# A change to a kernel

A Trainium2 kernel in raw Bass. Each change is traced through the code before it is run; then its result is given, and at the end why.

## The inputs

From the reference program:

~~~python
kernel_name = 'mk_perceiver_d2_seqx_r4_91a6d5'
~~~

The reference program's inputs, by name, type and shape:

~~~text
x: float32 [32, 64, 256]
ctx_1024: float32 [32, 1601, 256]
L0_xattn_W: float32 [256, 512]
L0_xattn_b: float32 [256]
L0_attn_Wq: float32 [256, 256]
L0_attn_bq: float32 [256]
L0_attn_Wk: float32 [256, 256]
L0_attn_bk: float32 [256]
L0_attn_Wv: float32 [256, 256]
L0_attn_bv: float32 [256]
L0_attn_Wo: float32 [256, 256]
L0_attn_bo: float32 [256]
L0_attn_slopes: float32 [16]
L0_ffn_w_gate: float32 [8, 256]
L0_ffn_w1: float32 [8, 256, 128]
L0_ffn_w2: float32 [8, 128, 256]
L0_ffn_w3: float32 [8, 256, 128]
L0_ffn_sw1: float32 [256, 256]
L0_ffn_sw2: float32 [256, 256]
L0_ffn_sw3: float32 [256, 256]
L0_ffn_expert_bias: float32 [8]
L1_xattn_Wq: float32 [256, 256]
L1_xattn_bq: float32 [256]
L1_xattn_Wk: float32 [256, 256]
L1_xattn_bk: float32 [256]
L1_xattn_Wv: float32 [256, 256]
L1_xattn_bv: float32 [256]
L1_xattn_Wo: float32 [256, 256]
L1_xattn_bo: float32 [256]
L1_attn_dw_w: float32 [256, 1, 4]
L1_attn_dw_b: float32 [256]
L1_attn_pw_w: float32 [256, 256]
L1_attn_pw_b: float32 [256]
L1_attn_conv_gamma: float32 [256]
L1_attn_gru_gamma: float32 [256]
L1_attn_ff_gamma: float32 [256]
L1_attn_w_hg: float32 [4, 64, 192]
L1_attn_w_out: float32 [4, 96, 64]
L1_attn_w_gate: float32 [256, 682]
L1_attn_w_value: float32 [256, 682]
L1_attn_w_ff_out: float32 [682, 256]
L1_ffn_w1: float32 [1024, 256]
L1_ffn_w2: float32 [256, 1024]
~~~

## The kernel

This version passes the check below. Parts that the changes do not touch are left out, as marked.

~~~python
from contextlib import ExitStack
import concourse.bass as bass
from concourse import mybir
F32 = mybir.dt.float32
BF16 = mybir.dt.bfloat16
F32R = mybir.dt.float32r
ACT = mybir.ActivationFunctionType
ALU = mybir.AluOpType
AX = mybir.AxisListType
P = 128
B, S, D = 32, 64, 256
KEYS = 1601
H, HD = 16, 16
C = D // P
NT = B * S // P
LN_EPS = 1e-5
KT = (KEYS + P - 1) // P
KF = KEYS // P
KR = KEYS - KF * P
KP = KT * P
NCH = (KEYS + 511) // 512
KCH = [(KEYS * n // NCH, KEYS * (n + 1) // NCH - KEYS * n // NCH) for n in range(NCH)]
NQ = len(KCH)
NTG = (KT + 3) // 4
VF = (KT + 1) // 2
STEPS = C * NQ
LEAD = 6
E, EH = 8, 128
DI = 96
FF = 682
FC = (FF + P - 1) // P
F1 = 1024
F1C = F1 // P
K = 4
W1 = HD + 1
MAGIC = 12582912.0
BIG = 3.0e38
RING = 8
# ... lines 39 to 64 stand in the diff
for _g in range(GROUPS):
    EX_M[10 + 4 * _g, "second"] = [("ex_turn", _g)]
    for _w in range(2):
        EX_M[11 + 4 * _g + 2 * _w, "first"] = [("ex_h0", 2 * _g + _w), ("ex_h1", 2 * _g + _w)]
        EX_M[11 + 4 * _g + 2 * _w, "second"] = [("ex_sum", 2 * _g + _w)]
L1_X = {(5, "B"): "conv_in", (6, "B"): "pw", (7, "B"): "gru_in", (7, "D"): "hg0", (8, "B"): "hg1", (10, "B"): "gow",
        (11, "B"): "ff_in", (11, "D"): "ff0", (12, "B"): "ff1", (12, "D"): "ff2", (13, "B"): "fow", (14, "B"): "xq",
        (15, "B"): "up0", (17, "B"): "hq", (17, "D"): "down"}
WEIGHTS = {"l0_xa": ["xa_w1", "xa_w2"], "l0_qk": ["wq", "wk"], "l0_v": ["wv"], "l0_wo": ["wo"], "l0_sw13": ["sw1", "sw3"],
           "l0_sw2": ["sw2"], "query": ["q"], "pw": ["pw"], "hg0": ["hg0"], "hg1": ["hg1"], "gow": ["gow"], "ff0": ["fg0", "fv0"],
           "ff1": ["fg1", "fv1"], "ff2": ["fg2", "fv2"], "fow": ["fo0", "fo1", "fo2"], "out": ["out0", "out1"],
           "up0": ["u0"], "up": ["u1"], "down": ["d0", "d1"], "ex_out": [f"w2_{n}" for n in range(E // 2)]}
class Chain:
    def __init__(self, eng, sem, n=0):
        self.eng, self.sem, self.n = eng, sem, n
    def __call__(self, ins):
        self.n += 1
        ins.then_inc(self.sem, 1)
    def wait(self):
        self.eng.wait_ge(self.sem, self.n)
    def go(self, ins):
        self(ins)
# ... lines 87 to 104 left out
def second_layer(b, k):
    for t in (b // 2 - 2, b // 2 - 1):
        q = STEPS * (b - 2 * t - 2) + k
        if 0 <= t < NT and q < L1_END:
            yield t, q
def first_layer(b, k):
    for i in range(NT):
        q = STEPS * b + k - L0_START[i]
        if 0 <= q < L0_END:
            yield i, q
def routing(b, k):
    for g in range(GROUPS):
        n = STEPS * b + k - ROUTE_AT[g]
# ... lines 118 to 121 left out
def query_place(b):
# ... lines 123 to 125 left out
    return (t, QUERIES_AT) if b >= 0 and b % 2 == 0 and t < NT else (None, 0)
def pieces(b, k, half):
    for what in (FIRST, SECOND)[half == "second"][k]:
        batch = b if what in OWN else b + 1
        if 0 <= batch < B and b >= -1:
            yield batch, *what
    if half == "first":
        for t, q in second_layer(b, k):
            if q == 15:
                yield t, "up", 1, 0
    for i, q in first_layer(b, k):
        for kind in L0_M.get((q, half), ()):
            yield i, kind, 0, 0
    for kind, n in EX_M.get((experts(b, k), half), ()):
        yield n, kind, 0, 0
def x_fills(b, k, place):
    t, at = query_place(b)
    if t is not None:
        if (k, place) == ((at + 1, "B") if t else (0, "D")):
            yield "query_in", t
        if (k, place) == ((at + 2, "D") if t else (1, "D")):
            yield "query", t
    for t, q in second_layer(b, k):
        if (q, place) in L1_X:
            yield L1_X[q, place], t
    if place == "A":
        if k == 3 and 0 <= b < B:
            yield "max1", b
# ... lines 154 to 162 stand in the diff
def weight_passes(b, k):
    for kind, at in (("wsum", WABS_AT), ("wround", WROUND_AT)):
        n = STEPS * b + k - at
        if 0 <= n < 8:
            yield kind, n
SLOTS = [(n // STEPS, n % STEPS) for n in range(FIRST_CYCLE, STEPS * B + L1_END)]
NUMBER, XNUMBER, USE, USES = {}, {}, {}, []
def count_all():
    def use(what, kind, cycle):
        names = [f"w13_{2 * what[0] + n}" for n in range(2)] if kind == "ex_table" else WEIGHTS.get(kind, ())
        for n, name in enumerate(names):
            USE[what, n] = len(USES)
            USES.append((what, cycle, name))
    def count(what, number, kind, cycle):
        number[what] = len(number)
        use(what, kind, cycle)
    for b, k in SLOTS:
        cycle = STEPS * b + k
        for what in x_fills(b, k, "A"):
            count(what, XNUMBER, what[0], cycle)
        for what in pieces(b, k, "first"):
# ... lines 184 to 187 left out
        for what in pieces(b, k, "second"):
# ... lines 189 to 191 left out
        for kind, n in weight_passes(b, k):
# ... lines 193 to 203 left out
def splits(b, k, late):
    g = STEPS * b + k - late
    for piece, at in enumerate((-1, 0, 1, 3)):
        n, rest = divmod(g - at, STEPS)
        if rest == 0 and 0 <= n + 1 < B:
            yield n + 1, piece
def sums(b, k):
    for j in range(1, 2 * NT):
        for c in range(C):
            if STEPS * b + k == (SUM_AT[j] - 2 + 2 * c if j > 1 else SUM_AT[j]):
                yield j, c
def max_step(b, k):
    s = STEPS * b + k + LEAD
    return s if 0 <= s < STEPS * B else None
def full(t):
    return t[tuple(slice(None) for _ in t.shape)]
def program(nc, d, out):
    with ExitStack() as ctx:
        sp = Space(nc, ctx)
        x = sp.sb("x", [P, NT, D])
# ... lines 224 to 248 left out
        stats, mv, rstd = sp.sb("stats", [P, 6]), sp.sb("mv", [P, 2]), sp.sb("rstd", [P, 1])
        first, y, rb = sp.sb("first", [P, D]), sp.sb("y", [P, D]), sp.sb("rb", [P, D])
# ... lines 251 to 269 left out
        stats0, mv0, rstd0 = sp.sb("stats0", [P, 6]), sp.sb("mv0", [P, 2]), sp.sb("rstd0", [P, 1])
# ... lines 271 to 280 left out
        logits = sp.sb("logits", [P, NT, E])
        ebias, below, upto = sp.sb("ebias", [P, E]), sp.sb("below", [P, E, E]), sp.sb("upto", [P, E, E])
        pair = sp.sb("pair", [P, NT, 2])
# ... lines 284 to 289 left out
        chosen = [sp.sb(f"chosen{s}", [P, NT, E]) for s in range(2)]
        weight = [sp.sb(f"weight{s}", [P, NT]) for s in range(2)]
# ... lines 292 to 321 left out
        (prep, var_ready, rstd_ready, sq_ready, rs_ready, rb_ready, biased, cv_ready, tanh_ready, a_ready, z_ready, h_ready,
         tf_ready, ff_ready, joined, gs_ready, xq_ready, hq_ready, x_done, stored) = (sp.sem(n) for n in (
             "prep", "var_ready", "rstd_ready", "sq_ready", "rs_ready", "rb_ready", "biased", "cv_ready", "tanh_ready", "a_ready",
# ... lines 325 to 330 left out
        (prep0, var0, rstd0_ready, norm0, biased0, half0, strips0, shifted0, exp0, p0_ready, O0_ready, th0_ready, first_kept, l0_done) = (
            sp.sem(n) for n in ("prep0", "var0", "rstd0_ready", "norm0", "biased0", "half0", "strips0", "shifted0", "exp0", "p0_ready",
# ... lines 333 to 349 left out
        def x_is_used(eng, *what):
            eng.wait_ge(x_used, XNUMBER[what] + 1)
# ... lines 352 to 355 left out
        with nc.Block() as block:
            @block.sync
            def _(sync):
                def whole(t, src, sem):
                    sync.dma_start(full(t), src).then_inc(sem, 16)
                def stream(u):
# ... lines 362 to 371 left out
                    if name in STREAM:
                        sync.dma_start(flat, d["ws"][:, STREAM.index(name), :]).then_inc(ring_landed[u % RING], 16)
                    else:
                        n = ("u0", "u1", "d0", "d1").index(name)
# ... lines 376 to 380 left out
                def load_sum(j, c):
                    sync.dma_start(summed[:, :], d["ctx"][2 * L0_TILE[j // 2] + j % 2, c]).then_inc(sum_landed, 16)
# ... lines 383 to 385 left out
                t0 = L0_TILE[0]
# ... lines 387 to 412 left out
                sync.dma_start(x[:, t0 + 1:NT, :], xs[:, t0 + 1:NT, :]).then_inc(x_in, 16)
                for b, k in SLOTS:
                    g = STEPS * b + k
                    for j in range(2, 2 * NT):
                        for c in range(C):
                            if g == SUM_AT[j] - 4 + 3 * c:
# ... lines 419 to 426 left out
                    if k == 5 and b >= -1 and b + 2 < B:
# ... lines 428 to 444 left out
                    for t, q in second_layer(b, k):
                        if q == L1_END - 1 and g + 1 < STEPS * B:
                            store(t)
                    while issued < len(USES) and USES[issued][1] <= g + 2 and USES[issued - RING][1] <= g:
                        stream(issued)
                        issued += 1
                for t in range(NT):
                    if STEPS * (2 * t + 2) + L1_END >= STEPS * B:
                        store(t)
                sync.wait_ge(stored, 16 * NT)
            @block.gpsimd
            def _(pool):
                pool.memset(raw[:, :, KEYS:KP], 0.0)
                pool.memset(neg_half[:, :], -0.5)
                pool.memset(ones[:, :], 1.0).then_inc(zeroed, 1)
                own = Chain(pool, pool_self)
                def inverse_deviation(mv_, rstd_, ready):
                    own.go(pool.tensor_scalar(rstd_[:, :], mv_[:, 1:2], LN_EPS, None, ALU.add))
                    pool.tensor_tensor(rstd_[:, :], rstd_[:, :], neg_half[:, :], ALU.pow).then_inc(ready, 1)
                def low_part(n, piece):
                    lo, hi, _ = PIECES[piece]
                    at = slice(lo * P, hi * P)
                    pool.wait_ge(high_ready, len(PIECES) * n + piece + 1)
                    for c in range(C):
# ... lines 469 to 489 stand in the diff
                    if not 0 <= b < B:
                        return
                    x_is_used(pool, "query", b // 2)
                    if b >= 2:
                        pool.wait_ge(bd_free, b - 1)
                    q = qT[:, :, (b % 2) * S:(b % 2 + 1) * S]
                    pool.tensor_tensor(bdq[b % 2][:, :, :, :], q.unsqueeze(2).to_broadcast([P, C, 2, S]),
                                       mask[:, 0:2].unsqueeze(1).unsqueeze(3).to_broadcast([P, C, 2, S]), ALU.mult).then_inc(bd_ready, 1)
                def split_max(b, c):
                    if not 0 <= b < B:
                        return
                    pool.wait_ge(nmx_ready, C * b + c + 1)
                    if b:
                        x_is_filled(pool, f"max{c}", b - 1)
                    own.go(pool.tensor_copy(mparts[c][:, :, 0], nmx[c][:, :]))
                    own.go(pool.tensor_tensor(mrest[:, :], nmx[c][:, :], mparts[c][:, :, 0], ALU.subtract))
                    own.go(pool.tensor_copy(mparts[c][:, :, 1], mrest[:, :]))
                    pool.tensor_tensor(mparts[c][:, :, 2], mrest[:, :], mparts[c][:, :, 1], ALU.subtract).then_inc(parts_ready, 1)
                    pool.wait_ge(parts_ready, C * b + c + 1)
                def queries(t, n):
                    if n == 0:
                        pool.wait_ge(q_var, t + 1)
                        inverse_deviation(qmv, qrstd, q_rstd)
# ... lines 513 to 519 left out
                def layer1(t, q):
                    if q in (3, 13):
                        pool.wait_ge(var_ready, 2 * t + (2 if q == 13 else 1))
                        inverse_deviation(mv, rstd, rstd_ready)
                    if q in (4, 6, 10):
                        inverse_norm(t, (4, 6, 10).index(q))
                    if q == 5:
                        pool.wait_ge(rb_ready, 3 * t + 1)
                        pool.tensor_tensor(first[:, :], first[:, :], pwb[:, :], ALU.add).then_inc(biased, 1)
# ... lines 529 to 547 left out
                    pool.wait_ge(cleared, 1)
                for b, k in SLOTS:
                    g = STEPS * b + k
                    if k == 0 and b >= 0:
                        block_queries(b + 1)
                    if k == 2 and b >= -1:
                        split_max(b, 1)
                        if b < 0:
                            block_queries(0)
                    if k == 6 and b >= -1:
                        split_max(b + 1, 0)
                    for n, piece in splits(b, k, 1):
                        low_part(n, piece)
                    t, at = query_place(b)
                    if t is not None:
                        if t == 0 and k == 0:
                            pool.wait_ge(in_, 112)
                        queries(t, k - at)
                    for t, q in second_layer(b, k):
                        if (t, q) == (0, 3):
                            pool.wait_ge(consts_in, 64)
                        layer1(t, q)
# ... lines 570 to 576 stand in the diff
                        clear()
                    for t, q in second_layer(b, k):
                        if q in (8, 9):
                            gates(t, q - 8)
            @block.tensor
            def _(pe):
                pe.wait_ge(basic_in, 32)
                pe.wait_ge(zeroed, 1)
                def fill(what):
                    n, kind, a, c = what
                    f, bank = NUMBER[what], bank_of(what)
                    if f >= 2:
                        pe.wait_ge(m_used[f % 2], f // 2)
                    if kind == "key":
                        k0, kn = KCH[a]
                        pe.wait_ge(low_ready, C * (len(PIECES) * n + piece_of((k0 + kn - 1) // P) + 1))
                        for at, (wp, xp) in enumerate(PARTS):
                            for cc in range(C):
                                mm = pe.matmul(bank[:, 0:kn + kn % 2], wks[wp][:, cc, c * P:(c + 1) * P], rowsT[xp][:, cc, k0:k0 + kn + kn % 2],
                                               start=(at == cc == 0), stop=(at == len(PARTS) - 1 and cc == C - 1))
                    elif kind == "value":
                        pe.wait_ge(low_ready, C * (len(PIECES) * n + piece_of(min(2 * a + 1, KT - 1)) + 1))
# ... lines 599 to 603 left out
                    elif kind == "up":
                        x_is_used(pe, "xq", n)
# ... lines 606 to 626 left out
                def layer0(what, i, kind, f, bank):
# ... lines 628 to 633 left out
                    if kind == "l0_xa":
                        wait_drained(pe, (i, "l0_turn1", 0, 0))
# ... lines 636 to 643 left out
                    if kind == "l0_qk":
                        wait_drained(pe, (i, "l0_turn2", 0, 0))
                        columns(pair_of[:, 0, :, :], weights(pe, what, 0), n0T)
                        return columns(pair_of[:, 1, :, :], weights(pe, what, 1), n0T)
                    if kind == "l0_v":
                        return tokens(bank[:, 0:D], weights(pe, what), n0T)
                    if kind == "l0_s0":
                        wait_drained(pe, (i, "l0_qk", 0, 0))
# ... lines 652 to 666 left out
                    if kind == "l0_s1":
                        return None
                    if kind in ("l0_pt0", "l0_pt1"):
# ... lines 670 to 674 left out
                    if kind in ("l0_pv0", "l0_pv1"):
                        e = int(kind[-1])
                        r = slice(e * S, (e + 1) * S)
                        wait_drained(pe, (i, "l0_v", 0, 0))
                        wait_drained(pe, (i, "l0_pt0", 0, 0))
                        wait_drained(pe, (i, "l0_pt1", 0, 0))
# ... lines 681 to 685 left out
                    if kind == "l0_wo":
                        wait_drained(pe, (i, "l0_pv1", 0, 0))
# ... lines 688 to 691 left out
                    if kind == "l0_sw13":
                        wait_drained(pe, (i, "l0_turn3", 0, 0))
                        columns(pair_of[:, 0, :, :], weights(pe, what, 0), n0T)
                        return columns(pair_of[:, 1, :, :], weights(pe, what, 1), n0T)
                    assert kind == "l0_sw2"
# ... lines 697 to 700 left out
                    wait_drained(pe, (i, "l0_sw13", 0, 0))
                    return tokens(bank[:, 0:D], weights(pe, what), hT0)
                def experts_fill(what, n, kind, f, bank):
# ... lines 704 to 715 left out
                    if kind == "ex_total":
                        pe.wait_ge(cnt_ready, GROUPS)
# ... lines 718 to 768 left out
                def scores(b, k):
                    c, g = k // NTG, k % NTG
                    step = STEPS * b + k
                    pe.wait_ge(max_used, min(STEPS * b + k + LEAD, STEPS * B))
                    if step:
                        pe.wait_ge(exp_ready, 4 * step)
                    if g == 0:
                        x_is_used(pe, f"max{c}", b)
                    ts = list(tiles(g))
# ... lines 778 to 794 left out
                def weigh(b, k):
                    if not 0 <= b < B:
# ... lines 797 to 799 left out
                    ts = list(tiles(g))
# ... lines 801 to 820 left out
                def fill_x(what):
# ... lines 822 to 844 left out
                    elif kind in ("conv_in", "gru_in", "ff_in"):
                        pe.wait_ge(rb_ready, 3 * n + ("conv_in", "gru_in", "ff_in").index(kind) + 1)
# ... lines 847 to 884 left out
                for b, k in SLOTS:
# ... lines 886 to 889 left out
                    if 0 <= b < B:
# ... lines 891 to 893 left out
                    for what in pieces(b, k, "first"):
                        fill(what)
                    for what in x_fills(b, k, "B"):
# ... lines 897 to 904 left out
                    for what in pieces(b, k, "second"):
# ... lines 906 to 909 left out
            def _(act):
                act.wait_ge(basic_in, 32)
                def drain(what):
                    n, kind, a, c = what
                    f, bank = NUMBER[what], bank_of(what)
                    if kind in ("value", "l0_xa", "l0_v", "l0_s0", "l0_s1", "l0_wo", "l0_sw2", "ex_total", "ex_sum", "ex_out"):
# ... lines 916 to 918 left out
                    if kind == "up":
                        act.wait_ge(gs_ready, n + 1)
                        act.activation(hb[:, 512:1024], bank[:, :], ACT.Gelu, scale=gs[:, 0:1]).then_inc(m_used[f % 2], 1)
# ... lines 922 to 926 left out
                    elif kind == "l0_qk":
# ... lines 928 to 936 left out
                    elif kind in ("l0_pt0", "l0_pt1"):
                        act.activation(PT[:, int(kind[-1]), :, :].rearrange("p j q -> p (j q)"), bank[:, :], ACT.Copy).then_inc(m_used[f % 2], 1)
                    elif kind in ("l0_pv0", "l0_pv1"):
                        if kind == "l0_pv1":
                            wait_drained(act, (n, "l0_pv0", 0, 0))
                        act.activation(O0[:, :, :], bank[:, 0:C * P].rearrange("p (c h q) -> p c h q", c=C, h=2)[:, :, 0, :],
                                       ACT.Copy, scale=mask[:, 0:1]).then_inc(O0_ready, 1)
                    elif kind == "l0_sw13":
                        act.activation(th0, pair_of[:, 0, :, :], ACT.Tanh, scale=0.5).then_inc(th0_ready, 1)
                    elif kind == "ex_first":
                        act.activation(firstT[:, :, :], bank[:, 0:C * E].rearrange("p (c e) -> p c e", c=C), ACT.Copy).then_inc(m_used[f % 2], 1)
                    elif kind == "ex_table":
                        if n >= 2:
                            act.wait_ge(table_in[n % 2], 64 * (n // 2))
                        act.activation(tabs[n % 2], bank[0:E, :].rearrange("p (g f) -> p g f", g=2), ACT.Copy).then_inc(m_used[f % 2], 1)
                        wait_drained(act, what)
                        act.sem_inc(tabs_ready, 1)
                    elif kind == "ex_turn":
                        for sem in table_in:
                            act.wait_ge(sem, 128)
                        act.activation(oneT.rearrange("p t g -> p (t g)"), bank[:, :], ACT.Copy).then_inc(m_used[f % 2], 1)
                    else:
                        assert kind in ("ex_h0", "ex_h1")
                        if kind == "ex_h1":
                            wait_drained(act, (n, "ex_h0", 0, 0))
# ... lines 962 to 967 stand in the diff
                    w = held(ts[0])
                    act.wait_ge(score_filled, step + 1)
                    if step >= 2:
                        act.wait_ge(weighed, step - 1)
                    for j in range(4):
                        act.activation(probT[step % 2][0:w, j, 0:len(ts), :].rearrange("p t q -> p (t q)"), SC[0:w, j, 0:len(ts) * P], ACT.Exp)\
                           .then_inc(exp_ready, 1)
                def drain_x(what):
                    kind, n = what
                    if kind not in ("query_in", "query", "conv_in", "gru_in", "ff_in", "hg0", "hg1", "ff0", "ff1", "ff2", "xq", "up0", "hq"):
                        return
                    x_is_filled(act, *what)
                    if kind == "query_in":
                        act.activation(nqT[:, :, :], Xc, ACT.Copy).then_inc(x_used, 1)
                    elif kind == "query":
                        act.wait_ge(q_scaled, 1)
                        if n:
                            act.wait_ge(bd_ready, 2 * n)
                        for c in range(C):
                            ins = act.activation(qT[:, c, :], Xc[:, c, :], ACT.Identity, bias=bq4[:, c:c + 1], scale=HD ** -0.5)
                        ins.then_inc(x_used, 1)
# ... lines 989 to 1008 left out
                    elif kind == "up0":
                        act.activation(hb[:, 0:512], X[:, :], ACT.Gelu, scale=gs[:, 0:1]).then_inc(x_used, 1)
# ... lines 1011 to 1016 left out
                    if n:
                        wait_filled(act, (n - 1, *what))
                    else:
                        act.wait_ge(zeroed, 1)
                    act.activation(rowsT[0][:, :, at], raw[:, :, at], ACT.Copy).then_inc(high_ready, 1)
                def context_sum(j, c):
                    if j == 1:
                        act.wait_ge(batch_landed, 32)
                        src = kT[c][:, 0:KEYS]
                    else:
                        act.wait_ge(sum_landed, 16 * (2 * (j - 2) + c + 1))
                        src = summed[:, :]
                    act.activation(src, src, ACT.Copy, accum_out=msum[:, j % 2, c:c + 1]).then_inc(sum_added, 1)
                    if c == C - 1:
                        act.wait_ge(sum_added, 2 * j)
                        if j >= 2:
                            wait_filled(act, (j // 2 - 1, "l0_xa", 0, 0))
                        else:
                            act.wait_ge(fast_sum, 1)
                        for e in range(j % 2 if j > 1 else 0, j % 2 + 1):
                            act.activation(means[:, :, e, :], msum[:, e, :].unsqueeze(2).to_broadcast([P, C, S]), ACT.Copy, scale=1.0 / KEYS)\
                               .then_inc(mean_ready, 1)
# ... lines 1039 to 1050 stand in the diff
                        if n == 0:
                            act.wait_ge(score_shifted, g + 1)
# ... lines 1053 to 1058 stand in the diff
                        drain(what)
                    for what in x_fills(b, k, "D"):
                        drain_x(what)
                    for n, piece in splits(b, k, 0):
                        high_part(n, piece)
            @block.vector
            def _(dve):
                own = Chain(dve, dve_self)
                go = own.go
                def spread(t, n):
                    return t.unsqueeze(len(t.shape)).to_broadcast(list(t.shape) + [n])
                def normalized(out_, rows_, mv_, rstd_):
                    return dve.tensor_scalar(out_, rows_, mv_[:, 0:1], rstd_[:, 0:1], ALU.subtract, ALU.mult)
                def statistics(rows_, stats_, mv_, ready):
                    go(dve.bn_stats(stats_[:, :], rows_))
                    dve.bn_aggr(mv_[:, :], stats_[:, :]).then_inc(ready, 1)
                def drain(what):
                    n, kind, a, c = what
                    f, bank = NUMBER[what], bank_of(what)
                    if kind == "value":
                        wait_filled(dve, what)
                        m = min(2 * a + 2, KT) - 2 * a
# ... lines 1081 to 1091 left out
                def drain_layer0(what, i, kind, f, bank):
                    xi = x[:, L0_TILE[i], :]
                    pair_of = bank.rearrange("p (a b t) -> p a b t", a=2, b=2)
                    if kind in ("l0_xa", "l0_wo"):
                        wait_filled(dve, what)
                        dve.wait_ge(biased0, 2 * i + (1 if kind == "l0_xa" else 2))
                        dve.tensor_tensor(xi, bank[:, 0:D], xi, ALU.add).then_inc(m_used[f % 2], 1)
                        wait_drained(dve, what)
                        statistics(xi, stats0, mv0, var0)
                    elif kind == "l0_v":
                        wait_filled(dve, what)
                        dve.tensor_tensor(V0[:, :], bank[:, 0:D], bv0[:, :], ALU.add).then_inc(m_used[f % 2], 1)
                    elif kind in ("l0_s0", "l0_s1"):
                        wait_filled(dve, what)
                        m = int(kind[-1])
                        dve.tensor_tensor(SA[:, m, :, :, :, :].rearrange("p j c b k -> p (j c) b k"),
                                          bank.rearrange("p (a b k) -> p a b k", a=4, b=2),
                                          alibi[:, m, :, :].unsqueeze(2).to_broadcast([P, 4, 2, S]), ALU.add).then_inc(m_used[f % 2], 1)
                    elif kind in ("l0_pv0", "l0_pv1"):
                        e = int(kind[-1])
                        dve.wait_ge(O0_ready, 2 * i + e + 1)
                        dve.scalar_tensor_tensor(out=oT0[:, :, e, :], in0=bank[:, 0:C * P].rearrange("p (c h q) -> p c h q", c=C, h=2)[:, :, 1, :],
                                                 scalar=mask[:, 1:2], in1=O0[:, :, :], op0=ALU.mult, op1=ALU.add).then_inc(m_used[f % 2], 1)
                    elif kind == "l0_sw13":
                        dve.wait_ge(th0_ready, i + 1)
                        go(dve.scalar_tensor_tensor(out=u0, in0=th0, scalar=1.0, in1=pair_of[:, 0, :, :], op0=ALU.add, op1=ALU.mult))
                        dve.scalar_tensor_tensor(out=hT0, in0=u0, scalar=0.5, in1=pair_of[:, 1, :, :], op0=ALU.mult, op1=ALU.mult)\
                            .then_inc(m_used[f % 2], 1)
                    elif kind == "l0_sw2":
                        wait_filled(dve, what)
                        dve.tensor_copy(logits[:, i, :], bank[:, D:D + E])
                        dve.tensor_tensor(xi, bank[:, 0:D], xi, ALU.add).then_inc(m_used[f % 2], 1)
                        wait_drained(dve, what)
                        dve.sem_inc(l0_done, 1)
                def layer0(i, q):
                    xi = x[:, L0_TILE[i], :]
# ... lines 1128 to 1135 stand in the diff
                        normalized(n0[:, :], xi, mv0, rstd0).then_inc(norm0, 1)
                def softmax_start(i):
                    wait_drained(dve, (i, "l0_s0", 0, 0))
                    wait_drained(dve, (i, "l0_s1", 0, 0))
                    go(dve.tensor_reduce(rowmax[:, :], SAs, AX.X, ALU.max))
                    dve.tensor_tensor(SAs, SAs, spread(rowmax[:, :], S), ALU.subtract).then_inc(shifted0, 1)
                def softmax_end(i):
                    dve.wait_ge(exp0, i + 1)
                    go(dve.tensor_reduce(rowsum[:, :], SAs, AX.X, ALU.add))
                    go(dve.reciprocal(rowsum[:, :], rowsum[:, :]))
                    dve.tensor_tensor(SAs, SAs, spread(rowsum[:, :], S), ALU.mult).then_inc(p0_ready, 1)
                def route(g, n):
                    at = slice(4 * g, 4 * g + 4)
                    pairs = bsc[:, :, :].rearrange("p t (g a) -> p t g a", a=2)
                    def others(sc, m):
                        return sc.unsqueeze(2).to_broadcast([P, 4, m, m])
                    def ties(m):
                        return below[:, 0:m, 0:m].unsqueeze(1).to_broadcast([P, 4, m, m])
                    if n == 0:
                        dve.wait_ge(l0_done, 4 * g + 4)
                        go(dve.tensor_reduce(m1[:, :], logits[:, at, :], AX.X, ALU.max))
# ... lines 1157 to 1200 left out
                def experts_step(e):
# ... lines 1202 to 1206 left out
                    if e >= 9 and (e - 9) % 4 == 0 and e < 9 + 4 * GROUPS:
# ... lines 1208 to 1256 left out
                        dve.tensor_reduce(nmx[c][:, :], mx[c][:, :, :], AX.X, ALU.max, negate=True).then_inc(nmx_ready, 1)
                def drain_x(what):
                    kind, n = what
                    if kind in ("max0", "max1"):
                        x_is_filled(dve, kind, n)
                        dve.tensor_copy(mT[n % 2][int(kind[-1])][:, :], X.bitcast(BF16)[:, 0:P]).then_inc(x_used, 1)
                    elif kind == "sums":
                        x_is_filled(dve, kind, n)
                        oTb = oT[:, :, n % 2 * S:(n % 2 + 1) * S]
                        dve.reciprocal(oTb, Xg).then_inc(x_used, 1)
                        x_is_used(dve, kind, n)
                        dve.tensor_tensor(oTb, osb[:, :, :], oTb, ALU.mult).then_inc(oT_ready, 1)
                    elif kind == "wabs":
                        x_is_filled(dve, kind, n)
                        dve.tensor_scalar(wsc[:, :], X[:, 0:2], 1.0 / (F1 * D), 1e-5, ALU.mult, ALU.max).then_inc(x_used, 1)
                        x_is_used(dve, kind, n)
                        own(dve.tensor_scalar(wfac[:, :], wsc[:, :], 1.0 / 127.0, None, ALU.mult))
                        own(dve.tensor_scalar(whalf[:, 0:2], wsc[:, :], 0.5, None, ALU.mult))
                        go(dve.tensor_scalar(whalf[:, 2:4], wsc[:, :], -0.5, None, ALU.mult))
                    elif kind == "out":
                        x_is_filled(dve, kind, n)
# ... lines 1278 to 1283 stand in the diff
                            dve.wait_ge(biased, n + 1)
                        ins = dve.tensor_tensor(y[:, :], X[:, 0:D], (first if kind == "pw" else y)[:, :], ALU.add)
                        ins.then_inc(x_used, 1)
                        x_is_used(dve, kind, n)
                        squares(y)
                    elif kind in ("ff0", "ff1", "ff2"):
                        r = int(kind[-1])
                        dve.wait_ge(tf_ready, 3 * n + r + 1)
                        go(dve.scalar_tensor_tensor(out=fu[:, :, :], in0=tf[:, :, :], scalar=1.0, in1=Xf[:, 0, :, :], op0=ALU.add, op1=ALU.mult))
                        dve.scalar_tensor_tensor(out=ff[:, 2 * r:2 * r + 2, :], in0=fu[:, :, :], scalar=0.5, in1=Xf[:, 1, :, :],
                                                 op0=ALU.mult, op1=ALU.mult).then_inc(ff_ready, 1)
                        dve.wait_ge(ff_ready, 3 * n + r + 1)
                        dve.sem_inc(x_used, 1)
                    elif kind == "fow":
                        x_is_filled(dve, kind, n)
                        dve.wait_ge(joined, n + 1)
                        xi = x[:, TILE[n], :]
                        dve.tensor_tensor(xi, X[:, 0:D], y[:, :], ALU.add).then_inc(x_used, 1)
                        x_is_used(dve, kind, n)
                        statistics(xi, stats, mv, var_ready)
                    elif kind == "down":
                        x_is_filled(dve, kind, n)
                        xi = x[:, TILE[n], :]
                        dve.scalar_tensor_tensor(out=xi, in0=X[:, 0:D], scalar=es[:, 0:1], in1=xi, op0=ALU.mult, op1=ALU.add).then_inc(x_used, 1)
                        x_is_used(dve, kind, n)
                        dve.sem_inc(x_done, 1)
                def squares(rows_):
                    dve.tensor_tensor_reduce(rb[:, :], rows_[:, :], rows_[:, :], 1.0, 0.0, ALU.mult, ALU.add, ss[:, 0:1]).then_inc(sq_ready, 1)
                def scaled(t, n, rows_):
                    dve.wait_ge(rs_ready, 3 * t + n + 1)
                    dve.tensor_scalar(rb[:, :], rows_[:, :], rs[:, 0:1], float(D) ** 0.5, ALU.mult, ALU.mult).then_inc(rb_ready, 1)
                def queries(t, n):
                    xi = x[:, TILE[t], :]
                    if n == 0:
                        dve.wait_ge(l0_done, L0_PLACE.index(t) + 1)
                        if TILE[t] == 0:
                            dve.wait_ge(experts_done, 1)
                        statistics(xi, qstats, qmv, q_var)
                    if n == (1 if t else 0):
                        dve.wait_ge(q_rstd, t + 1)
# ... lines 1324 to 1344 stand in the diff
                        for c in range(C):
                            own(dve.tensor_scalar(cvv[:, c, :, :], uT[:, c, :, 0:S], dw[:, c, 0:1], dwb[:, c:c + 1], ALU.mult, ALU.add))
                        for n in range(1, K):
                            own.wait()
                            for c in range(C):
                                ins = dve.scalar_tensor_tensor(out=cvv[:, c, :, :], in0=uT[:, c, :, n:n + S], scalar=dw[:, c, n:n + 1],
                                                               in1=cvv[:, c, :, :], op0=ALU.mult, op1=ALU.add)
                                if n < K - 1:
                                    own(ins)
                        ins.then_inc(cv_ready, 1)
                    if q in (8, 9):
                        r = q - 8
                        h = slice(2 * r, 2 * r + 2)
                        dve.wait_ge(tanh_ready, 2 * t + r + 1)
                        dve.tensor_scalar(a[:, h, :], tg[:, h, :], -0.5, 0.5, ALU.mult, ALU.add).then_inc(a_ready, 1)
                        own(dve.tensor_scalar(th[:, h, :], th[:, h, :], 0.0, 0.5, ALU.min, ALU.mult))
                        dve.wait_ge(a_ready, 2 * t + r + 1)
                        own(dve.memset(a[:, h, :].rearrange("p h (b l) -> p (h b) l", l=S)[:, :, 0:1], 0.0))
                        x_is_used(dve, f"hg{r}", t)
                        own.wait()
                        go(dve.tensor_tensor(v[:, h, :], v[:, h, :], th[:, h, :], ALU.add))
# ... lines 1366 to 1369 left out
                    if q == 13:
                        dve.wait_ge(rstd_ready, 2 * t + 2)
                        go(normalized(y[:, :], xi, mv, rstd))
# ... lines 1373 to 1383 left out
                def hidden_scale(t):
                    wait_drained(dve, (t, "up", 1, 0))
                    x_is_used(dve, "up0", t)
# ... lines 1387 to 1430 left out
                for b, k in SLOTS:
# ... lines 1432 to 1442 left out
                        if (i, q) == (0, 6):
                            split_weights()
                    for t, q in second_layer(b, k):
                        layer1(t, q)
                    for n, step in routing(b, k):
                        if step == 0:
                            route(n, step)
                    for what in x_fills(b, k, "A"):
                        drain_x(what)
                    for what in pieces(b, k, "first"):
                        drain(what)
                    for what in x_fills(b, k, "B"):
                        drain_x(what)
                    maxima(b, k)
                    if k == 0 and 0 <= b - 1 < B:
                        dve.wait_ge(o_ready, b)
                        dve.tensor_copy(osb[:, :, :], Og).then_inc(o_used, 1)
                    for what in x_fills(b, k, "C"):
                        drain_x(what)
                    for what in pieces(b, k, "second"):
                        drain(what)
# ... lines 1464 to 1472 stand in the diff
                            route(n, step)
                    experts_step(experts(b, k))
                    for what in x_fills(b, k, "D"):
                        drain_x(what)
                    for kind, n in weight_passes(b, k):
                        weight_pass(kind, n)
                    if (b, k) == (0, 0):
                        dve.wait_ge(consts_in, 64)
                        go(dve.tensor_scalar(gam[:, :, :], gam[:, :, :], 1.0, None, ALU.add))
                        go(dve.tensor_tensor(dw[:, :, :], dw[:, :, :], gam[:, 0, :].unsqueeze(2).to_broadcast([P, C, K]), ALU.mult))
                        dve.sem_inc(prep, 1)
                dve.wait_ge(x_used, len(XNUMBER))
def kernel(**inputs):
    import numpy as np
    import concourse.bacc as bacc
    from concourse.bass_utils import run_bass_kernel_spmd
    a = {k: np.ascontiguousarray(v) for k, v in inputs.items()}
    f = np.float32
    def lhs(w):
        return np.ascontiguousarray(w.reshape(-1, P, w.shape[1]).transpose(1, 0, 2))
    def col(v):
# ... lines 1494 to 1534 left out
    ins = {
        "x": a["x"].reshape(B * S, D),
        "ctx": np.ascontiguousarray(a["ctx_1024"].transpose(0, 2, 1)).reshape(B, C, P, KEYS),
# ... lines 1538 to 1547 left out
        "pair": (2 * (np.array(L0_TILE)[None, :, None] * P + r[:, None, None]) + np.arange(2)[None, None, :]).astype(f),
# ... lines 1549 to 1560 left out
    out = nc.dram_tensor("out_0_dram", (B * S, D), F32, kind="ExternalOutput").ap()
    program(nc, d, out)
    res = run_bass_kernel_spmd(nc, [{f"in_{k}_dram": v for k, v in ins.items()}], core_ids=[0])
    return res.results[0]["out_0_dram"].reshape(B, S, D)
~~~

## The check

Each version is built for the chip and then run in the instruction-level simulator with its race detector on. The run must end, and the outputs must be finite and agree with the reference within bounds. A version can fail by a data race, a semaphore race, a deadlock, NaN or inf, wrong values, a read of memory that it has not written, or a refusal by the build. The simulator fills memory that was never written with NaN and refuses most reads of bytes that still belong to an earlier tile.

## Change 1, to the kernel above

~~~diff
--- before.py
+++ after.py
@@ -39,26 +39,26 @@
 PARTS = ((0, 1), (1, 0), (0, 0))
 assert NTG == NQ == 4 and VF == 7
 TILE = list(range(1, NT)) + [0]
-L0_PLACE = [0, 1, 2, 3, NT - 1] + list(range(4, NT - 1))
+L0_PLACE = [0, 1, 2, 3, 4, NT - 1] + list(range(5, NT - 1))
 L0_TILE = [TILE[p] for p in L0_PLACE]
-L0_START = [-21, -9, 3, 15, 27] + [39 + 14 * n for n in range(NT - 5)]
-SUM_AT = [-20, -20, -15, -9] + [L0_START[i] + (-5, 0)[e] for i in range(2, NT) for e in range(2)]
+L0_START = [-25, -11] + [3 + 14 * n for n in range(NT - 2)]
+SUM_AT = [-24, -24, -18, -11] + [L0_START[i] + (-5, 1)[e] for i in range(2, NT) for e in range(2)]
 GROUPS = 4
-ROUTE_AT = [L0_START[4 * g + 3] + 12 for g in range(GROUPS)]
+L0_END = 14
+ROUTE_AT = [L0_START[4 * g + 3] + L0_END for g in range(GROUPS)]
 EXPERTS_AT = ROUTE_AT[-1]
 WABS_AT, WROUND_AT = 0, 9
-FIRST_CYCLE = -24
+FIRST_CYCLE = -28
 QUERIES_AT = 3
 L1_END = 19
 EXPERTS_END = EXPERTS_AT + 28
 STREAM = ["xa_w1", "xa_w2", "wq", "wk", "wv", "wo", "sw1", "sw3", "sw2", "q", "pw", "hg0", "hg1", "gow",
           "fg0", "fg1", "fg2", "fv0", "fv1", "fv2", "fo0", "fo1", "fo2", "out0", "out1"] + \
          [f"w13_{g}" for g in range(E)] + [f"w2_{n}" for n in range(E // 2)] + [f"b{n}" for n in range(8)]
-L0_M = {(1, "first"): ["l0_turn1"], (1, "second"): ["l0_xa"], (2, "first"): ["l0_turn2"], (2, "second"): ["l0_qk"],
-        (3, "first"): ["l0_v"], (3, "second"): ["l0_s0", "l0_s1"], (6, "second"): ["l0_pt0"], (7, "first"): ["l0_pt1"],
-        (7, "second"): ["l0_pv0"], (8, "first"): ["l0_pv1"], (8, "second"): ["l0_wo"], (10, "first"): ["l0_turn3"],
-        (10, "second"): ["l0_sw13"], (11, "first"): ["l0_sw2"]}
-L0_END = 12
+L0_M = {(1, "second"): ["l0_turn1"], (2, "first"): ["l0_xa"], (3, "second"): ["l0_turn2"], (4, "first"): ["l0_qk"],
+        (4, "second"): ["l0_v"], (5, "second"): ["l0_s0", "l0_s1"], (8, "second"): ["l0_pt0"], (9, "first"): ["l0_pt1"],
+        (9, "second"): ["l0_pv0"], (10, "first"): ["l0_pv1"], (10, "second"): ["l0_wo"], (12, "second"): ["l0_turn3"],
+        (13, "first"): ["l0_sw13"], (13, "second"): ["l0_sw2"]}
 EX_M = {(0, "second"): [("ex_first", 0)], (8, "second"): [("ex_total", 0)], (26, "second"): [("ex_out", 0)]}
 for _n in range(4):
     EX_M[1 + _n, "second"] = [("ex_table", _n)]
@@ -154,9 +154,9 @@
         if k == 7 and 0 <= b + 1 < B:
             yield "max0", b + 1
     if place == "C":
-        if k == 1 and 0 <= b - 1 < B:
+        if k == 2 and 0 <= b - 1 < B:
             yield "sums", b - 1
-        if k == 2 and 0 <= b - 1 < B and (b - 1) % 2:
+        if k == 3 and 0 <= b - 1 < B and (b - 1) % 2:
             yield "out", b - 1
         if STEPS * b + k == WABS_AT + 8:
             yield "wabs", 0
@@ -469,21 +469,16 @@
                         pool.tensor_tensor(rowsT[1][:, c, at], raw[:, c, at], rowsT[0][:, c, at], ALU.subtract).then_inc(low_ready, 1)
                 def layer0(i, q):
                     xi = x[:, L0_TILE[i], :]
-                    if q == 0:
-                        pool.wait_ge(var0, 3 * i + 1)
+                    if q in (0, 2, 11):
+                        pool.wait_ge(var0, 3 * i + (0, 2, 11).index(q) + 1)
                         inverse_deviation(mv0, rstd0, rstd0_ready)
                     if q == 1:
                         pool.wait_ge(norm0, 3 * i + 1)
                         pool.tensor_tensor(xi, xi, xab[:, :], ALU.add).then_inc(biased0, 1)
-                        pool.wait_ge(var0, 3 * i + 2)
-                        inverse_deviation(mv0, rstd0, rstd0_ready)
-                    if q == 2:
+                    if q == 3:
                         pool.wait_ge(norm0, 3 * i + 2)
                         pool.tensor_tensor(xi, xi, bo0[:, :], ALU.add).then_inc(biased0, 1)
-                    if q == 9:
-                        pool.wait_ge(var0, 3 * i + 3)
-                        inverse_deviation(mv0, rstd0, rstd0_ready)
-                    if q == 10 and L0_TILE[i] == 0:
+                    if q == 12 and L0_TILE[i] == 0:
                         pool.wait_ge(norm0, 3 * i + 3)
                         pool.tensor_copy(first8[:, :], n0[0:E, :]).then_inc(first_kept, 1)
                 def block_queries(b):
@@ -570,7 +565,7 @@
                     for i, q in first_layer(b, k):
                         if (i, q) == (0, 1):
                             pool.wait_ge(xab_in, 16)
-                        if (i, q) == (0, 2):
+                        if (i, q) == (0, 3):
                             pool.wait_ge(early_in, 128)
                         layer0(i, q)
                     if (b, k) == (-3, 0):
@@ -962,6 +957,9 @@
                         elif n:
                             wait_drained(act, (n - 1, "ex_h1", 0, 0))
                         act.activation(thE[:, :, :], bank.rearrange("p (t f) -> p t f", t=2)[:, :, 0:EH], ACT.Tanh, scale=0.5).then_inc(ex_tanh, 1)
+                def load_table(b, k, func):
+                    if any(q == 15 for t, q in second_layer(b, k)):
+                        act.preload_act_table(func)
                 def exps(b, k):
                     step = STEPS * b + k
                     ts = list(tiles(k % NTG))
@@ -1039,12 +1037,13 @@
                 for b, k in SLOTS:
                     if 0 <= b < B:
                         exps(b, k)
+                    load_table(b, k, ACT.Gelu)
                     if (b, k) == (-1, 0):
                         act.wait_ge(in_, 112)
                     for what in pieces(b, k, "first"):
                         drain(what)
                     for i, q in first_layer(b, k):
-                        if q == 5:
+                        if q == 7:
                             act.wait_ge(shifted0, i + 1)
                             act.activation(SAs, SAs, ACT.Exp).then_inc(exp0, 1)
                     for g, n in routing(b, k):
@@ -1053,6 +1052,7 @@
                             act.activation(score[:, :, :], score[:, :, :], ACT.Exp).then_inc(score_exp, 1)
                     for what in x_fills(b, k, "B"):
                         drain_x(what)
+                    load_table(b, k, ACT.Exp)
                     for j, c in sums(b, k):
                         context_sum(j, c)
                     for what in pieces(b, k, "second"):
@@ -1128,8 +1128,8 @@
                     if q == 0:
                         dve.wait_ge(x_in if i else x0_in, 32 if i else 16)
                         statistics(xi, stats0, mv0, var0)
-                    if q in (1, 2, 10):
-                        n = (1, 2, 10).index(q)
+                    if q in (1, 3, 12):
+                        n = (1, 3, 12).index(q)
                         dve.wait_ge(rstd0_ready, 3 * i + n + 1)
                         if n == 0 and i and L0_TILE[i - 1] == 0:
                             dve.wait_ge(first_kept, 1)
@@ -1278,6 +1278,8 @@
                         dve.wait_ge(q_biased, n // 2 + 1)
                         xi = x[:, TILE[n // 2], :]
                         dve.tensor_tensor(xi, X[:, 0:D], xi, ALU.add).then_inc(x_used, 1)
+                        x_is_used(dve, kind, n)
+                        statistics(xi, stats, mv, var_ready)
                     elif kind in ("pw", "gow"):
                         x_is_filled(dve, kind, n)
                         if kind == "pw":
@@ -1324,21 +1326,16 @@
                         normalized(nq[:, :], xi, qmv, qrstd).then_inc(q_norm, 1)
                 def layer1(t, q):
                     xi = x[:, TILE[t], :]
-                    if q == 3:
-                        x_is_used(dve, "out", 2 * t + 1)
-                        statistics(xi, stats, mv, var_ready)
                     if q == 4:
                         dve.wait_ge(rstd_ready, 2 * t + 1)
                         go(normalized(first[:, :], xi, mv, rstd))
                         squares(first)
-                    if q == 5:
-                        scaled(t, 0, first)
-                    if q == 7:
-                        scaled(t, 1, y)
-                    if q == 11:
-                        scaled(t, 2, y)
                 def layer1_later(t, q):
                     xi = x[:, TILE[t], :]
+                    if q == 4:
+                        scaled(t, 0, first)
+                    if q in (6, 10):
+                        scaled(t, 1 + q // 10, y)
                     if q == 5:
                         x_is_used(dve, "conv_in", t)
                         cvv = cv[:, :, :].rearrange("p c (b l) -> p c b l", l=S)
@@ -1464,9 +1461,9 @@
                     for t, q in second_layer(b, k):
                         layer1_later(t, q)
                     for i, q in first_layer(b, k):
-                        if q == 4:
+                        if q == 6:
                             softmax_start(i)
-                        if q == 5:
+                        if q == 7:
                             softmax_end(i)
                     for n, step in routing(b, k):
                         if step:
~~~

### Trace

1. Hunks in order.
 - Schedule: `L0_PLACE`, `L0_START`, `SUM_AT`, `L0_END` 12 to 14, `ROUTE_AT`, `FIRST_CYCLE` -28, and `L0_M`, which places the first-layer PSUM fills.
 - `x_fills`: "sums" k 1 to 2, "out" k 2 to 3, both on bank X.
 - Pool `layer0`: `var0`/`rstd0_ready` at q 0, 2, 11; `biased0` at 1, 3; `first_kept` at 12; the `early_in` wait moves to (0, 3).
 - ACT: new `load_table` with calls for Gelu and Exp; the first-layer Exp moves from q 5 to 7.
 - DVE `layer0`: normalizes at q 1, 3, 12 (`n0`, `norm0`).
 - DVE "out": gains `statistics` (`stats`, `mv`, `var_ready`); `layer1` loses it at q 3.
 - `scaled` (`rb`, `rb_ready`) moves to `layer1_later` at q 4, 6, 10; the softmax moves to q 6 and 7.

2. Constants. `NT = 2048/128 = 16`. `STEPS = C * NQ = 2 * 4 = 8`. The new `L0_START` has 2 + 14 = 16 entries: -25, -11, 3, 17, 31, 45, 59, 73, ..., 185. `L0_PLACE` is 0, 1, 2, 3, 4, 15, 5, 6, ..., 14, a permutation of 16. `SUM_AT` has 4 + 28 = 32 entries, enough for j up to 31. The first slot, -28, lies before -25. Lengths agree.

3. First layer on Pool and DVE. For tile i, DVE statistics at q 0 raise `var0` to 3i+1, Pool answers at q 0, and DVE waits `rstd0_ready` 3i+1 at q 1. `l0_xa` is drained at (2, first), raising `var0` to 3i+2; Pool answers at q 2 and DVE waits at q 3. `l0_wo` at (10, second) raises it to 3i+3; Pool answers at q 11, DVE waits at q 12. `biased0` 2i+1 comes from Pool at q 1, before the drain at q 2; 2i+2 comes at q 3, before q 10. The counts match. `n0` of the next tile is written at its q 1, which is this tile's q 15, after the `l0_turn3` fill at q 12.

4. Does Pool jam at second-layer q 3? It waits `var_ready` 2t+1, now raised by "out" at place C of that same slot. "out" of n = 2t+1 runs at b = 2t+2, k = 3, so q = 3. In that slot the printed DVE first-layer waits before C need Pool's work of earlier slots (step 3). Pool's q 3 wait is therefore met. The q 13 count is 2t+2 from "fow", after "out". The new `statistics` follows `x_is_used(dve, kind, n)`, which waits for the write of xi. The removed wait on "out" is thus replaced by the one printed in the added lines.

5. `scaled` earlier. At q 4 DVE runs `squares(first)` in `layer1`, Pool runs `inverse_norm` in the same slot, and DVE waits `rs_ready` 3t+1 in `layer1_later`. Before `inverse_norm` at q 6, Pool runs `split_max(b + 1, 0)`: its maximum ends at step 8(b+1)+3, and with LEAD 6 that is k = 5, one slot earlier. At q 10 (k = 2) `split_max(b, 1)` needs step 8b+7, reached at k = 1. Index `1 + q // 10` gives 1 for 6 and 2 for 10. PE reads `rb` at 5 B, 7 B, 11 B, each later than its `scaled`. These orders hold.

6. Does each tile finish the first layer before its query? DVE `queries(t, 0)` has `dve.wait_ge(l0_done, L0_PLACE.index(t) + 1)`. `l0_done` is raised by DVE itself in the `l0_sw2` drain, now at (13, "second"), so tile index i finishes at `L0_START[i] + 13`.

7. When is the query of t? The line that sets t in `query_place` is left out. It can be bounded: for t above 0 the return needs an even b, and places "query_in" at k = 4 B and "query" at k = 5 D. Pool's `block_queries(b + 1)` at k = 0 of b waits `x_is_used(pool, "query", ...)` for tile (b+1)//2. For tile t that is first met at b = 2t-1, k = 0. Pool's own `queries` for t must precede this on its in-order stream, so b is at most 2t-2. Hence "query_in" of t falls no later than cycle 16(t-1)+4, and `queries(t, 0)` at k = 3 falls at 16(t-1)+3.

8. Run it for the new schedule.
 - t = 1: index 1 finishes at -11+13 = 2; query at 3.
 - t = 2: 3+13 = 16; query at 19.
 - t = 3: 17+13 = 30; query at 35.
 - t = 4: index 4, 31+13 = 44; query at 51.
 - t = 5: index 6, because place 15 sits at index 5. 59+13 = 72; query at 67.

 The last is late by five slots. The old numbers closed: t = 4 at index 5 gave 39+11 = 50 against 51, and t = 5 gave 53+11 = 64 against 67. This also agrees with the bound of step 7.

9. Follow t = 5. Around cycle 67 (b = 8, k = 3) DVE waits `l0_done` >= 7. Only six first-layer tiles are done: indices 0 to 5, the last at 45+13 = 58. The seventh increment stands in DVE's own stream at cycle 72, behind this wait. Could a later DVE call in the left-out lines rescue it? No: PE must fill "query_in" for t = 5 by cycle 68 from `nq`, which `normalized(nq...)` writes after those statistics, while PE's own `l0_sw13` and `l0_sw2` fills for index 6 come at cycle 72. A cycle stands either way.

10. Remaining places. t = 6: index 7, 73+13 = 86 against 83, also late. t = 7: 100 against 99, late. t = 8: 114 against 115 closes. `load_table` only adds table loads between ACT instructions; the Trainium skill's "ScalarE: Activation LUTs" page says a load swaps the active set, which touches no SBUF or PSUM tensor of the kernel. The PE waits for "sums" at k = 2 are left out and are not judged.

11. Weighing: the step 8 fault does not depend on timing. DVE would stop at an unsatisfiable `l0_done` wait for t = 5, and PE, Pool and ACT would then stop behind it. No printed line shows a race or a wrong value met earlier. The forecast is a deadlock.

Verdict before the run: it deadlocks (chance of passing: 4 in 100).

### Result

The version deadlocked.

~~~text
DeadlockException: Deadlock detected!
simulate(): machine quiescent with 20 timeline(s) still parked — deadlock:
  core 0 I-2011: parked on SemWait { wait: SyncWait { sync_type: semaphore, id: 142, ant_name: Some("q_var"), wait_mode: sem_ge_imm, wait_value: Some(6), wait_reg: None }, receive_overhead_ns: 35 }
  core 0 I-28074: parked on SemWait { wait: SyncWait { sync_type: semaphore, id: 100, ant_name: Some("m_filled0"), wait_mode: sem_ge_imm, wait_value: Some(120), wait_reg: None }, receive_overhead_ns: 8 }
  core 0 I-32250: parked on SemWait { wait: SyncWait { sync_type: semaphore, id: 192, ant_name: Some("l0_done"), wait_mode: sem_ge_imm, wait_value: Some(7), wait_reg: None }, receive_overhead_ns: 7 }
[cut]
~~~

## Trying a fix

Step 8 found it, and step 9 followed it: `l0_done` parked at 7 is DVE's query of t = 5, and `q_var` at 6 is Pool waiting for that query. `m_filled0` at 120 is another parked wait; the list is cut. Place 15 must move to index 8 or later.

~~~diff
--- before.py
+++ after.py
@@ -40,5 +40,5 @@
 assert NTG == NQ == 4 and VF == 7
 TILE = list(range(1, NT)) + [0]
-L0_PLACE = [0, 1, 2, 3, 4, NT - 1] + list(range(5, NT - 1))
+L0_PLACE = list(range(8)) + [NT - 1] + list(range(8, NT - 1))
 L0_TILE = [TILE[p] for p in L0_PLACE]
 L0_START = [-25, -11] + [3 + 14 * n for n in range(NT - 2)]
~~~

Tiles t = 5, 6, 7 now finish at 58, 72, 86 against queries at 67, 83, 99; t = 8, at index 9, finishes at 114 against 115, and the margin grows by two per tile afterwards. Tile 0 finishes at 100, before the experts at 199. Starts, sums and fill counts stay. The risk is a second fault in left-out lines, which the early stop hid; success is more likely than not. Chance of passing: 77 in 100.

The patched version passed the check.

The run confirms that moving place 15 to index 8 removes the deadlock in the simulator; the patched version was not run on a chip. The patch cures the fault and adds no wait. It gives up tile 0's early turn: its first layer ends at cycle 100 instead of 58. "must move to index 8 or later" holds for the starts as they stand: with place 15 at index 7, t = 7 would finish at 100 against its query at 99. Earlier entries in `L0_START`, with slots to match, were not tried.

## Why change 1 failed

The deciding rule comes from the code: an in-order stream may not wait on a count that only its own later instruction raises. Before the change, the first-layer starts and the index of place 15 in `L0_PLACE` fitted together, so each increment stood ahead of the query that counts it. A chip would hang as well (not run); the Trainium skill's "Debugging Trainium Hangs" lists unsatisfiable semaphore waits as a cause.

The trace in hindsight. The forecast was right, and by the real cause. Step 8 decided it, and its values hold when recounted. Steps 7 and 9 rested partly on left-out lines, the body of `query_place` and the DVE call of `queries`; the parked waits bear out that t = 5 is the first to stop. The lateness of places 6 and 7, found in step 10, has the same cause and is absent from the patched version. That version keeps the other hunks and passed, which agrees in the simulator with the orders that steps 3 to 5 found.

To carry over. When a software-pipelined schedule changes its spacing, its stage length or the place of an out-of-order item, compare for every item the cycle of its last increment with the cycle of the wait that counts it, above all just after the inserted item.
